# A change to a kernel

A Trainium2 kernel in Tile for eight cores. Each change is traced through the code before it is run; then its result is given, and at the end why.

## The inputs

From the reference program:

~~~python
kernel_name = 'mk_sandwich_d2_jaxref_r8_121982'
~~~

The reference program's inputs, by name, type and shape, before any split over the cores:

~~~text
L0_attn_X: bfloat16 [2, 1024, 128]
L0_attn_W_qkv: bfloat16 [128, 3072]
L0_attn_W_out: bfloat16 [1024, 128]
L0_ffn_norm_weight: bfloat16 [128]
L0_ffn_router_w: bfloat16 [8, 128]
L0_ffn_sw1: bfloat16 [128, 512]
L0_ffn_sb1: bfloat16 [512]
L0_ffn_sw2: bfloat16 [512, 128]
L0_ffn_sb2: bfloat16 [128]
L0_ffn_ew1: bfloat16 [8, 128, 512]
L0_ffn_eb1: bfloat16 [8, 512]
L0_ffn_ew2: bfloat16 [8, 512, 128]
L0_ffn_eb2: bfloat16 [8, 128]
L1_attn_Wq: bfloat16 [2048, 128]
L1_attn_Wk: bfloat16 [2048, 128]
L1_attn_Wv: bfloat16 [2048, 128]
L1_attn_Wo: bfloat16 [128, 2048]
L1_attn_lambda_q1: bfloat16 [8, 128]
L1_attn_lambda_k1: bfloat16 [8, 128]
L1_attn_lambda_q2: bfloat16 [8, 128]
L1_attn_lambda_k2: bfloat16 [8, 128]
L1_attn_rms_scale: bfloat16 [256]
L1_ffn_w1_w: bfloat16 [512, 128]
L1_ffn_w1_s: bfloat16 [512]
L1_ffn_w2_w: bfloat16 [512, 128]
L1_ffn_w2_s: bfloat16 [512]
L1_ffn_h1_w: bfloat16 [512, 512]
L1_ffn_h1_s: bfloat16 [512]
L1_ffn_h2_w: bfloat16 [512, 512]
L1_ffn_h2_s: bfloat16 [512]
L1_ffn_w3_w: bfloat16 [128, 512]
L1_ffn_w3_s: bfloat16 [128]
~~~

## The kernel

This version passes the check below. Parts that the changes do not touch are left out, as marked.

~~~python
import math
import concourse.bass as bass
from concourse import mybir
from concourse.masks import make_identity
AF = mybir.ActivationFunctionType
ALU = mybir.AluOpType
AX = mybir.AxisListType.X
ENG = mybir.EngineType
BF, F16, F32, I32, U32 = (
    mybir.dt.bfloat16,
    mybir.dt.float16,
    mybir.dt.float32,
    mybir.dt.int32,
    mybir.dt.uint32,
# ... lines 15 to 33 left out
def kernel(tc, ins, outs):
    nc = tc.nc
    V, S, G, T = nc.vector, nc.scalar, nc.gpsimd, nc.tensor
    out = outs[0]
    with (
        tc.tile_pool(name="cst", bufs=1) as cst,
        tc.tile_pool(name="ps", bufs=1, space=bass.MemoryType.PSUM) as ps,
    ):
        cur = {}
        def ptile(tag, shape, dt=F32):
            return ps.tile(shape, dt, name="ps" + tag, tag=tag, bufs=2 if tag == "S" else 1)
        def wk(shape, dt, name, **kw):
            return cur["wk"].tile(shape, dt, name=name, **kw)
        def st(shape, dt, name, **kw):
            return cur["st"].tile(shape, dt, name=name, **kw)
# ... lines 49 to 59 left out
        G.memset(rows[:], 0.0)
# ... lines 61 to 82 left out
        for r0, n, src in layout:
            nc.sync.dma_start(out=rows[r0 : r0 + n, :], in_=src)
# ... lines 85 to 110 left out
        G.memset(ones32[:], 1.0)
        bd = cst.tile([128, 128], F32, name="bd")
        G.memset(bd[:], 0.0)
        G.memset(bd[0:64, 0:64], 1.0)
        G.memset(bd[64:128, 64:128], 1.0)
        mhalf = cst.tile([128, 8], F32, name="mhalf")
        G.memset(mhalf[:], -0.5)
        onesb = cst.tile([128, 1], BF, name="onesb")
        G.memset(onesb[:], 1.0)
        iota = cst.tile([128, 8], F32, name="iota")
        for e in range(8):
            G.memset(iota[:, e : e + 1], float(e))
        cbt = [cst.tile([128, 9], F32, name="cbt%d" % r) for r in range(2)]
        for r in range(2):
            G.memset(cbt[r][:, 8:9], 1.0)
        idb = cst.tile([128, 128], BF, name="idb")
        idh = cst.tile([128, 128], F16, name="idh")
        V.tensor_copy(idb[:], id32[:])
        V.tensor_copy(idh[:], id32[:])
        ident = {F32: id32, BF: idb, F16: idh}
# ... lines 131 to 136 left out
        fi = cst.tile([1, 1], I32, name="fi")
        w1T = cst.tile([128, 512], BF, name="w1T")
        w2T = cst.tile([128, 512], BF, name="w2T")
        h1T = cst.tile([128, 4, 512], BF, name="h1T")
# ... lines 141 to 146 stand in the diff
                    if not held.get(t):
                        held[t] = True
                        return t
                yield
        def rel(t):
            held[t] = False
        def rest(n):
            for _ in range(n):
                yield
        def step(side):
            for g in list(side):
                try:
                    next(g)
                except StopIteration:
                    side.remove(g)
        def drain(side):
            while side:
                step(side)
        def run(g):
            res = None
            while True:
                try:
                    next(g)
                except StopIteration as e:
                    return e.value
        anchor = [None]
        def delay(inst):
            if anchor[0] is not None:
                tc.add_manual_dep(inst.ins, anchor[0].ins.name, mybir.DependencyInfo(mybir.DependencyClass.NoSync, mybir.DependencyReason.DATA), reason="exchange latency")
        def exchange(dst, src, pattern, kind):
            with tc.collective(replica_groups=GROUPS, shared_outs=[dst[:]], sems=1) as cc:
                (recv,) = cc.sems
                inc = cc.remote_dma_broadcast_einops(dst[:], src, remote_sem=recv, **{kind: pattern})
                cc.wait_inc(recv, inc, acquire=[dst[:]])
        def network(safe):
# ... lines 182 to 185 left out
            def guard():
                sq = wk([128, 384], BF, "sq", bufs=1)
                acc = wk([128, 2], F32, "sqacc")
                S.activation(sq[:], W[:], AF.Square, accum_out=acc[:, 0:1])
                S.activation(sq[:, 0:128], Wo0[:], AF.Square, accum_out=acc[:, 1:2])
                pg = ptile("E", [128, 2, 128])
# ... lines 192 to 194 left out
                gr = wk([128, 2, 128], BF, "gr", bufs=1)
                V.tensor_tensor(out=gr[:], in0=pg[:], in1=bd[:].unsqueeze(1).to_broadcast([128, 2, 128]), op=ALU.mult)
                pf = ptile("B", [128, 2])
                T.matmul(pf[:], lhsT=ones32[:], rhs=acc[:], start=True, stop=True)
                pm = ptile("O", [128, 2, 128])
# ... lines 200 to 202 left out
                m = wk([128, 128], F32, "gm", bufs=1)
                S.copy(m[:], pm[:, 0, :])
                f2 = wk([128, 2], F32, "f2")
                V.tensor_scalar(out=f2[:], in0=pf[:], scalar1=1e17, scalar2=1.0, op0=ALU.min, op1=ALU.max)
                f1 = wk([128, 1], F32, "f1")
                V.tensor_tensor(out=f1[:], in0=f2[:, 0:1], in1=f2[:, 1:2], op=ALU.mult)
                V.tensor_scalar(out=gF[:], in0=f1[:], scalar1=F16_LIMIT, scalar2=0.0, op0=ALU.is_lt, op1=ALU.add)
                yield
                rs = wk([128, 1], F32, "grs")
                pr = wk([128, 128], F32, "gpr", bufs=1)
                V.scalar_tensor_tensor(out=pr[:], in0=pm[:, 1, :], scalar=1.0, in1=m[:], op0=ALU.mult, op1=ALU.mult, accum_out=rs[:])
                pt = ptile("B", [128, 2])
                T.matmul(pt[:, 0:1], lhsT=bd[:], rhs=rs[:], start=True, stop=True)
                lim = (L0_LIMIT / (SC0 * 128.0)) ** 4
                yield
                V.tensor_scalar(out=gam[:], in0=pt[:, 0:1], scalar1=lim, scalar2=gF[:], op0=ALU.is_lt, op1=ALU.mult)
            if safe:
                Wd = st([128, 384], F32, "W32")
                V.tensor_copy(Wd[:], W[:])
                Wod = st([128, 128], F32, "Wo32")
# ... lines 223 to 225 left out
            mv0 = [st([128, 8, 2], F32, "mv0", tag="mv0%d" % b) for b in range(2)]
            hT, KT, QT, Va = [], [], [], []
            for b in range(2):
                t = "s" if safe else "%d" % b
                hT.append(None)
                KT.append(None)
                QT.append(None)
                Va.append(None)
            def alloc0(b):
                t = "s" if safe else "%d" % b
                hT[b] = st([128, 8, 128], D0, "hT", tag="hT" + t)
                KT[b] = st([128, 8, 128], D0, "KT", tag="KT" + t)
                QT[b] = st([128, 8, 128], D0, "QT", tag="QT" + t)
                Va[b] = st([128, 8, 2, 65], D0, "Va", tag="Va" + t)
                G.memset(Va[b][:, :, :, 64:65], 1.0)
            xc = [st([128, 128], F32, "xc", tag="xc%d" % b) for b in range(2)]
            mu = [st([128, 2], F32, "mu", tag="mu%d" % b) for b in range(2)]
            def scaled(o, i, g, eng):
                if safe:
                    V.tensor_copy(o, i)
                elif eng == "v":
                    V.tensor_scalar(out=o, in0=i, scalar1=g, scalar2=0.0, op0=ALU.mult, op1=ALU.add)
                else:
                    S.activation(o, i, AF.Copy, scale=g)
            def norm0(b, half, fast):
# ... lines 251 to 253 left out
                rs = wk([128, 4], F32, "rs0", bufs=2)
# ... lines 255 to 259 left out
                V.tensor_scalar(out=ve[:], in0=mv0[b][:, sl, 1], scalar1=1e-5, scalar2=0.0, op0=ALU.add, op1=ALU.add)
                G.tensor_tensor(out=rs[:], in0=ve[:], in1=mhalf[:, 0:4], op=ALU.pow)
                return rs
            def apply0(b, half, rs, act):
                h = wk([128, 4, 128], D0, "h0", tag="h0" + sfx, bufs=2)
                nm = wk([128, 4], F32, "nm0", bufs=2)
# ... lines 266 to 268 left out
                for i in range(4):
                    c = 4 * half + i
                    if act and i >= 2:
                        S.activation(h[:, i, :], x[b][:, c, :], AF.Identity, scale=rs[:, i : i + 1], bias=nm[:, i : i + 1])
# ... lines 273 to 275 left out
            def flip0(b, half, h, tag, eng):
                pt = ptile(tag, [128, 4, 128], D0)
                for i in range(4):
                    T.transpose(pt[:, i, :], h[:, i, :], ident[D0][:])
                o = hT[b][:, 4 * half : 4 * half + 4, :]
                if eng == "v":
                    V.tensor_copy(o, pt[:])
                else:
                    S.copy(o, pt[:])
            def proj(b, i, half, dst, g, tag, eng):
                pk = ptile(tag, [128, 4, 128])
                T.matmul(pk[:], lhsT=Wd[:, i:384:3], rhs=hT[b][:, 4 * half : 4 * half + 4, :], start=True, stop=True)
                scaled(dst[:, 4 * half : 4 * half + 4, :], pk[:], g, eng)
# ... lines 289 to 293 left out
            def own(b):
                V.tensor_copy(mu[b][:], mv0[b][:, bass.ds(pid, 1), :].rearrange("p a f -> p (a f)"))
                V.tensor_scalar(out=xc[b][:], in0=x[b][:, bass.ds(pid, 1), :].rearrange("p a f -> p (a f)"), scalar1=mu[b][:, 0:1], scalar2=0.0, op0=ALU.subtract, op1=ALU.add)
            def head(b):
# ... lines 298 to 307 left out
                flip0(b, 0, h0, "A", "v")
                h1 = apply0(b, 1, rs[1], not safe)
                next(gg, None)
                proj(b, 1, 0, KT[b], gF[:], "O", "v")
                proj(b, 0, 0, QT[b], gam[:], "E", "s")
                flip0(b, 1, h1, "B", "v")
                proj(b, 1, 1, KT[b], gF[:], "A", "s")
                vproj(b, 0, "O", "v")
                vproj(b, 1, "E", "v")
            def head_late(b):
                alloc0(b)
                for half in range(2):
                    rs = norm0(b, half, False)
# ... lines 321 to 337 stand in the diff
                own(b)
            def safe_probs(score, scale):
                s = ptile("S", [128, 2, 512])
                for n in range(2):
# ... lines 342 to 345 left out
                V.tensor_scalar(out=nm[:], in0=m[:], scalar1=-scale, scalar2=0.0, op0=ALU.mult, op1=ALU.add)
                e = wk([128, 8, 128], F32, "e")
                S.activation(e[:].rearrange("p a b -> p (a b)"), s[:].rearrange("p a b -> p (a b)"), AF.Exp, scale=scale, bias=nm[:])
                pT = wk([128, 8, 128], F32, "pT")
                for n in range(2):
                    pt = ptile("A", [128, 4, 128])
                    for c in range(4):
                        T.transpose(pt[:, c, :], e[:, 4 * n + c, :], id32[:])
                    V.tensor_copy(pT[:, 4 * n : 4 * n + 4, :], pt[:])
                return pT
            snd, rcv = [None, None], [None, None]
            def send_tile(b):
                snd[b] = st([128, 8, 128], D0, "snd", tag="snds" if safe else "snd%d" % b)
            def normalize(Os):
                On = wk([128, 4, 128], D0, "On", tag="On" + sfx)
                rl = wk([128, 2, 4], F32, "rl0")
                for j in range(2):
                    V.reciprocal(rl[:, j, :], Os[j][:, :, 64])
                for j in range(2):
# ... lines 365 to 371 stand in the diff
                OT = wk([128, 4, 128], D0, "OT", tag="OT" + sfx)
# ... lines 373 to 379 stand in the diff
                if qh == 0:
                    send_tile(b)
                V.tensor_copy(snd[b][:, 4 * qh : 4 * qh + 4, :], po[:])
                rel(t)
                if qh == 1:
                    rcv[b] = st([128, 8, 128], D0, "rcv", tag="rcvs" if safe else "rcv%d" % b)
                    exchange(rcv[b], snd[b][:], "R p S f -> S p R f", "rearrange")
            def l0_safe(b):
                for qh in range(2):
                    Os = [ptile("OE"[j], [128, 4, 65]) for j in range(2)]
# ... lines 390 to 395 left out
                    run(post0(b, qh, normalize(Os)))
            var = [None, None]
            def advance(b, o, eps, dt, name):
                s6 = wk([128, 6], F32, "as6")
                V.bn_stats(s6[:], o)
                junk = wk([128, 128], F32, "junk", bufs=1)
# ... lines 402 to 406 left out
                V.tensor_scalar(out=ve[:], in0=mv[:, 1:2], scalar1=1e-5, scalar2=0.0, op0=ALU.add, op1=ALU.add)
                r = wk([128, 1], F32, "ar")
                G.tensor_tensor(out=r[:], in0=ve[:], in1=mhalf[:, 0:1], op=ALU.pow)
                pv = mu[b][:, 1:2] if var[b] is None else var[b][:]
                vpe = wk([128, 1], F32, "vpe")
                V.tensor_scalar(out=vpe[:], in0=pv, scalar1=eps or 0.0, scalar2=0.0, op0=ALU.add, op1=ALU.add)
                q = wk([128, 1], F32, "aq")
                V.tensor_scalar(out=q[:], in0=mv[:, 1:2], scalar1=r[:], scalar2=cov[:], op0=ALU.mult, op1=ALU.add)
                s = wk([128, 1], F32, "as")
                if eps is not None:
                    v2 = wk([128, 1], F32, "av2")
                    V.tensor_scalar(out=v2[:], in0=q[:], scalar1=r[:], scalar2=vpe[:], op0=ALU.mult, op1=ALU.add)
                    G.tensor_tensor(out=s[:], in0=v2[:], in1=mhalf[:, 0:1], op=ALU.pow)
                t = wk([128, 128], F32, "at")
                V.tensor_scalar(out=t[:], in0=o, scalar1=mv[:, 0:1], scalar2=r[:], op0=ALU.subtract, op1=ALU.mult)
                if eps is None:
                    x4 = wk([128, 128], BF, name)
                    V.scalar_tensor_tensor(out=x4[:], in0=t[:], scalar=mu[b][:, 0:1], in1=xc[b][:], op0=ALU.add, op1=ALU.add)
                    return x4
                xn = wk([128, 128], F32, "xn%d" % b, tag="xn%d" % b, bufs=2)
                V.tensor_tensor(out=xn[:], in0=t[:], in1=xc[b][:], op=ALU.add)
                xc[b] = xn
                vn = wk([128, 1], F32, "vn%d" % b, tag="vn%d" % b, bufs=2)
                V.tensor_scalar(out=vn[:], in0=q[:], scalar1=r[:], scalar2=pv, op0=ALU.mult, op1=ALU.add)
                var[b] = vn
                h = wk([128, 128], dt, name, tag=name + sfx)
                V.tensor_scalar(out=h[:], in0=xn[:], scalar1=s[:], scalar2=0.0, op0=ALU.mult, op1=ALU.add)
                return h
            ag = [None, None]
            src1 = [None, None]
# ... lines 437 to 444 stand in the diff
                    if k == 0:
                        delay(mm)
# ... lines 447 to 453 stand in the diff
                V.tensor_scalar(out=nTb[:], in0=pn[:], scalar1=vec[:, 36:37], scalar2=0.0, op0=ALU.mult, op1=ALU.add)
                nT = wk([128, 128], F32, "nT")
                V.tensor_scalar(out=nT[:], in0=pn[:], scalar1=vec[:, 36:37], scalar2=0.0, op0=ALU.mult, op1=ALU.add)
                rel(t)
                yield
# ... lines 459 to 465 stand in the diff
                    V.tensor_scalar(out=z[:], in0=pl[:], scalar1=-1.0, scalar2=80.0, op0=ALU.mult, op1=ALU.min)
                    rel(t)
                    yield
                    ez = wk([128, 8], F32, "ez")
                    with tc.high_priority():
                        S.activation(ez[:], z[:], AF.Exp)
                    pr = wk([128, 8], F32, "pr")
                    V.tensor_scalar(out=pr[:], in0=ez[:], scalar1=1.0, scalar2=0.0, op0=ALU.add, op1=ALU.add)
# ... lines 474 to 479 left out
                    V.tensor_scalar(out=sm[:], in0=mx[:, 0:1], scalar1=mx[:, 1:2], scalar2=1e-6, op0=ALU.add, op1=ALU.add)
# ... lines 481 to 484 left out
                    ws = wk([128, 2], F32, "ws")
                    V.tensor_scalar(out=ws[:], in0=mx[:, 0:2], scalar1=sm[:], scalar2=0.0, op0=ALU.mult, op1=ALU.add)
                    c2 = wk([128, 8], F32, "c2")
                    V.tensor_scalar(out=c2[:], in0=iota[:], scalar1=ixf[:, 1:2], scalar2=ws[:, 1:2], op0=ALU.is_equal, op1=ALU.mult)
# ... lines 489 to 505 stand in the diff
                        if e in PE_BIAS:
                            T.matmul(ph[:, c, :], lhsT=rows[0:36, :], rhs=idb[0:36, 4 * e + c : 4 * e + c + 1].to_broadcast([36, 128]), start=False, stop=True)
                    hb = wk([128, 4, 128], BF, "hb", tag="hb", bufs=4)
                    if e in PE_BIAS and act():
                        S.activation(hb[:], ph[:], AF.Relu)
                    elif e in PE_BIAS:
                        V.tensor_scalar(out=hb[:], in0=ph[:], scalar1=0.0, scalar2=0.0, op0=ALU.max, op1=ALU.add)
                    else:
                        V.tensor_tensor(out=hb[:], in0=ph[:], in1=nb1[:, 4 * e : 4 * e + 4].unsqueeze(2).to_broadcast([128, 4, 128]), op=ALU.max)
                    hbs[e] = hb
                    rel(t)
                def w2(e):
                    for c in range(4):
                        T.matmul(eo[:, e % 4, :], lhsT=hbs[e][:, c, :], rhs=ew2[:, e, c, :], start=(c == 0), stop=(c == 3 and e < 8))
                    if e == 8:
                        T.matmul(eo[:, 0, :], lhsT=cT[:], rhs=cbias[:], start=False, stop=True)
                def fold(e):
                    na = wk([128, 128], F32, "facc", tag="facc", bufs=3)
                    if e == 0:
                        V.tensor_scalar(out=na[:], in0=eo[:, 0, :], scalar1=cb[:, 0:1], scalar2=0.0, op0=ALU.mult, op1=ALU.add)
                    else:
                        V.scalar_tensor_tensor(out=na[:], in0=eo[:, e % 4, :], scalar=cb[:, e : e + 1], in1=acc[0][:], op0=ALU.mult, op1=ALU.add)
# ... lines 528 to 532 left out
                    if e >= 2:
                        fold(e - 2)
                    yield
                w2(8)
# ... lines 537 to 547 stand in the diff
                rel(t)
                ag[b] = st([128, 8, 258], D1, "ag", tag="ags" if safe else "ag%d" % b)
                exchange(ag[b], src1[b][:], "R p f -> S p R f", "repeat")
            Q1 = [[None] * 4, [None] * 4]
            P = [{}, {}]
# ... lines 553 to 559 stand in the diff
                        T.matmul(pq[:, i, :], lhsT=com["t"][:, m // 2, (m % 2) * 128 : (m % 2) * 128 + 128], rhs=src1[b][:, 130:258], start=True, stop=True)
                    qt = st([128, 4, 128], D1, "q1", tag="q1%d%s" % (mq, "s" if safe else "%d" % b))
                    if mq % 2 or safe:
                        V.tensor_copy(qt[:], pq[:])
                    else:
                        S.copy(qt[:], pq[:])
                    Q1[b][mq] = qt
                    rel(t)
                    yield
            def l1_scores(i):
                b, o, c = i // 16, i // 8 % 2, i % 8
                s = ptile("S", [128, 2, 512])
# ... lines 572 to 574 left out
            def l1_exp(i, s):
                b, o, c = i // 16, i // 8 % 2, i % 8
                pt = cur["pp"].tile([128, 8, 128], BF, name="P", tag="P", bufs=20)
                anchor[0] = S.activation(pt[:].rearrange("p a b -> p (a b)"), s[:].rearrange("p a b -> p (a b)"), AF.Exp, scale=SC1)
                P[b][o, c] = pt
            oacc = [None, None]
            def l1_values(b, o):
# ... lines 582 to 590 stand in the diff
                            pT = safe_probs(lambda s, n: [T.matmul(s[:, n, 128 * k : 128 * k + 128], lhsT=qm, rhs=ag[b][:, 4 * n + k, 130:258], start=True, stop=True) for k in range(4)], SC1)
                        for c in range(8):
                            l = pT[:, c, :] if safe else P[b][o, c][:, 2 * hh + i, :]
                            T.matmul(U[:, i, :], lhsT=l, rhs=ag[b][:, c, 0:129], start=(c == 0), stop=(c == 7))
                        if i == 0:
                            yield
                    rl = wk([128, 2], F32, "rl1")
                    V.reciprocal(rl[:], U[:, :, 128])
                    rl2 = wk([128, 1], F32, "rl2")
                    V.tensor_tensor(out=rl2[:], in0=rl[:, 1:2], in1=com["lam"][:, h : h + 1], op=ALU.mult)
# ... lines 601 to 611 stand in the diff
                UT = wk([128, 4, 128], D1, "UT", tag="UT" + sfx)
# ... lines 613 to 619 stand in the diff
                TU = wk([128, 4, 128], D1, "TU", tag="TU" + sfx)
# ... lines 621 to 627 stand in the diff
                    T.matmul(pm[:, hh : hh + 1], lhsT=TU[:, hh, :], rhs=one, start=True, stop=True)
                ms = wk([128, 4], F32, "ms")
                V.tensor_scalar(out=ms[:], in0=pm[:], scalar1=1.0 / 256.0, scalar2=1e-5, op0=ALU.mult, op1=ALU.add)
# ... lines 631 to 637 stand in the diff
                yield
                yield
                for hh in range(4):
                    na = wk([128, 128], F32, "oacc%d" % b, tag="oacc%d" % b, bufs=2)
                    if oacc[b] is None:
                        V.tensor_scalar(out=na[:], in0=pb[:, hh, :], scalar1=rr[:, hh : hh + 1], scalar2=0.0, op0=ALU.mult, op1=ALU.add)
                    else:
                        V.scalar_tensor_tensor(out=na[:], in0=pb[:, hh, :], scalar=rr[:, hh : hh + 1], in1=oacc[b][:], op0=ALU.mult, op1=ALU.add)
                    oacc[b] = na
                rel(t)
# ... lines 648 to 661 stand in the diff
                yield
                th = wk([128, 4, 128], F32, "th", bufs=1)
                S.activation(th[:], pa[:], AF.Tanh, scale=0.5)
# ... lines 665 to 671 stand in the diff
                yield
                hb = wk([128, 4, 128], BF, "hb1", tag="hb1%d" % b, bufs=1)
                V.scalar_tensor_tensor(out=hb[:], in0=gg[:], scalar=0.5, in1=pc[:], op0=ALU.mult, op1=ALU.mult)
                rel(t)
# ... lines 676 to 691 stand in the diff
                x4 = advance(b, po[:], None, BF, "x4")
                rel(t)
                fin = wk([128, 8, 128], BF, "fin", bufs=1)
                exchange(fin, x4[:], "R p f -> S p R f", "repeat")
                nc.sync.dma_start(out=out[b].rearrange("(r p) f -> p r f", p=128), in_=fin[:])
            def prep_l1():
                cs = st([128, NW], D1, "cs")
                if safe:
                    wq = st([128, 2, 128], F32, "wq32")
                    wk_ = st([128, 2, 128], F32, "wk32")
                    wv = st([128, 2, 128], F32, "wv32")
                    wo = st([128, 256], F32, "wo32")
                    for d, s in ((wq, wq1), (wk_, wk1), (wv, wv1), (wo, wo1)):
# ... lines 705 to 711 stand in the diff
                rsc = wk([128, 2], F32, "rsc")
                V.tensor_scalar(out=rsc[:], in0=vec[:, 62:64], scalar1=1.0 - LAMBDA_INIT, scalar2=0.0, op0=ALU.mult, op1=ALU.add)
                woT = wk([128, 2, 128], D1, "woT", tag="woT" + sfx, bufs=1)
# ... lines 715 to 721 stand in the diff
                for e in range(2):
                    T.matmul(pa[:, 2, :], lhsT=wv[:, e, :], rhs=wv[:, e, :], start=(e == 0), stop=(e == 1))
                for e in range(2):
                    T.matmul(pa[:, 3, :], lhsT=wv[:, e, :], rhs=woT[:, e, :], start=(e == 0), stop=(e == 1))
                V.tensor_copy(cs[:, 256:512], pa[:, 2:4, :].rearrange("p a b -> p (a b)"))
                ll = wk([128, 2], F32, "ll")
                V.tensor_tensor(out=ll[:], in0=vec[:, 64:68:2], in1=vec[:, 65:68:2], op=ALU.mult)
                if safe:
                    V.tensor_copy(cs[:, 0:256], pa[:, 0:2, :].rearrange("p a b -> p (a b)"))
                    G.memset(cs[:, 513:514], 0.0)
                else:
                    a = wk([128, 2, 128], BF, "A", bufs=1)
# ... lines 734 to 740 stand in the diff
                V.tensor_scalar(out=le[:], in0=pl[:], scalar1=38.0, scalar2=0.0, op0=ALU.min, op1=ALU.add)
                rel(t)
                yield
                ex = wk([128, 2], F32, "lex")
                S.activation(ex[:], le[:], AF.Exp)
# ... lines 746 to 752 stand in the diff
                    n1 = wk([128, 2, 128], BF, "N1", bufs=1)
# ... lines 754 to 760 stand in the diff
                    n2 = wk([128, 2, 128], F32, "N2", bufs=1)
                    V.tensor_copy(n2[:], pn2[:])
                    rel(t)
                    rs = wk([128, 2], F32, "grs1")
                    n3 = wk([128, 128], F32, "N3", bufs=1)
                    for m in range(2):
# ... lines 767 to 773 stand in the diff
                    lim = (L1_LIMIT / (128.0 * SC1)) ** 8
                    V.tensor_scalar(out=g1[:], in0=pt[:], scalar1=lim, scalar2=0.0, op0=ALU.is_lt, op1=ALU.add)
                    rel(t)
                    V.tensor_tensor(out=cs[:, 0:256].rearrange("p (a b) -> p a b", a=2), in0=a[:], in1=g1[:].unsqueeze(2).to_broadcast([128, 2, 128]), op=ALU.mult)
# ... lines 778 to 780 left out
                    G.memset(cs[:, 516:520], 0.0)
                com["t"] = st([128, 8, NW], D1, "com")
                exchange(com["t"], cs[:], "R p f -> S p R f", "repeat")
                yield from rest(6)
                lam = st([128, 8], F32, "lam")
                tails = com["t"][:, :, 512:514] if safe else com["t"][:, :, 512:516].bitcast(F32)
                delay(V.tensor_copy(lam[:], tails[:, :, 0]))
                com["lam"] = lam
                if not safe:
                    oks = wk([128, 8], F32, "oks")
                    delay(V.tensor_copy(oks[:], tails[:, :, 1]))
# ... lines 792 to 804 stand in the diff
                V.tensor_copy(vecb[:], pv[:, 0:36])
                V.tensor_scalar(out=nb1[:], in0=vec[:, 0:36], scalar1=-1.0, scalar2=0.0, op0=ALU.mult, op1=ALU.add)
                rel(t)
                yield
            def prep_ffn0():
                z = wk([128, 36, 9], BF, "zb", bufs=1)
                G.memset(z[:], 0.0)
                es = [e for e in range(9) if e not in PE_BIAS]
# ... lines 813 to 819 stand in the diff
                        T.matmul(pb[0:9, :], lhsT=z[:, 4 * e + c, :], rhs=ew2[:, e, c, :], start=(e == es[0] and c == 0), stop=(e == es[-1] and c == 3))
                    yield
                V.tensor_tensor(out=cbias[:], in0=pb[0:9, :], in1=b2[:], op=ALU.add)
                rel(t)
            def prep_ffn1():
                jobs = []
                for n, c0, dst in ((w1n, 45, w1T), (w2n, 49, w2T)):
                    jobs.append(([n[:, c, :] for c in range(4)], [vec[:, c0 + c : c0 + c + 1] for c in range(4)], dst[:]))
                for n, c0, dst in ((h1n, 53, h1T), (h2n, 57, h2T)):
# ... lines 829 to 851 stand in the diff
                    rel(t)
                    yield
            def prep():
# ... lines 855 to 867 stand in the diff
                        run(l1_project(b, o, Un))
                    run(ffn1_b(b, run(ffn1_a(b))))
                return
            side = []
            gap = [False]
            def act():
# ... lines 874 to 882 stand in the diff
                yield from rest(1)
                yield from head_late(1)
            def l0_scores(i):
                b, qh, c = i // 16, i // 8 % 2, i % 8
                s = ptile("S", [128, 2, 512])
# ... lines 888 to 892 left out
            def l0_values(i):
                b, qh, c = i // 16, i // 8 % 2, i % 8
                if c == 0:
                    Os[0] = [ptile("OE"[j], [128, 4, 65]) for j in range(2)]
                for j in range(2):
                    for g in range(4):
                        T.matmul(Os[0][j][:, g, :], lhsT=P[0][i][:, j, g * 128 : (g + 1) * 128], rhs=Va[b][:, c, j, :], start=(c == 0 and g == 0), stop=(c == 7), skip_group_check=True)
                if c == 7:
                    return normalize(Os[0])
            if True:
                head(0)
                side += [tail_q0(), prep()]
                ss = {0: l0_scores(0), 1: l0_scores(1)}
                for i in range(32):
                    pt = cur["pp"].tile([128, 2, 512], BF, name="P", tag="P", bufs=20)
                    anchor[0] = S.activation(pt[:], ss.pop(i)[:], AF.Exp, scale=SC0)
                    P[0][i] = pt
                    if i + 2 < 32:
                        ss[i + 2] = l0_scores(i + 2)
                    if i >= 1:
# ... lines 913 to 925 stand in the diff
                    step(side)
                qs = l1_q(0)
                side.insert(0, qs)
                while Q1[0][3] is None:
                    step(side)
                gap[0] = False
# ... lines 932 to 946 stand in the diff
                        while Q1[1][3] is None:
                            if q1gen is None and ag[1] is not None:
                                q1gen = l1_q(1)
                                side.insert(0, q1gen)
                            step(side)
                        side.append(finish(1))
                    l1_exp(i, ss.pop(i))
                    if i + 2 < 32:
                        ss[i + 2] = l1_scores(i + 2)
                    if q1gen is None and ag[1] is not None:
# ... lines 957 to 968 stand in the diff
                yield from late(b)
        with (
            tc.tile_pool(name="fst", bufs=1) as cur["st"],
            tc.tile_pool(name="fwk", bufs=2) as cur["wk"],
            tc.tile_pool(name="fpp", bufs=1) as cur["pp"],
        ):
            network(False)
        held.clear()
        v = nc.values_load(fi[0:1, 0:1], min_val=0, max_val=1)
        with tc.If(v != 0):
            with (
                tc.tile_pool(name="sst", bufs=1) as cur["st"],
                tc.tile_pool(name="swk", bufs=1) as cur["wk"],
            ):
                network(True)
~~~

## The check

Each version is built for the chip and then run in the instruction-level simulator with its race detector on. The run must end, and the outputs must be finite and agree with the reference within bounds. A version can fail by a data race, a semaphore race, a deadlock, NaN or inf, wrong values, a read of memory that it has not written, or a refusal by the build. The simulator fills memory that was never written with NaN and refuses most reads of bytes that still belong to an earlier tile. Tile gives a tile its slot at its first write; tiles of one tag take their slots in the order in which the code first writes them, while other ready work may be reordered; a deadlock over slots is found when the kernel is built.

## Change 1, to the kernel above

~~~diff
--- before.py
+++ after.py
@@ -141,6 +141,7 @@
         h2T = cst.tile([128, 4, 512], BF, name="h2T")
         w3T = cst.tile([128, 4, 128], BF, name="w3T")
         held = {}
+        side_tags = ["A", "B"]
         def acq(*tags):
             while True:
                 for t in tags:
@@ -321,17 +322,17 @@
                     yield from rest(2)
                     h = apply0(b, half, rs, False)
                     yield
-                    t = yield from acq("A", "B")
+                    t = yield from acq(*side_tags)
                     flip0(b, half, h, t, "v")
                     rel(t)
                     yield
                 for half in range(2):
                     for i, dst, g in ((1, KT[b], gF), (0, QT[b], gam)):
-                        t = yield from acq("A", "B")
+                        t = yield from acq(*side_tags)
                         proj(b, i, half, dst, g[:], t, "v")
                         rel(t)
                         yield
-                    t = yield from acq("A", "B")
+                    t = yield from acq(*side_tags)
                     vproj(b, half, t, "v")
                     rel(t)
                     yield
@@ -365,7 +366,7 @@
                     V.tensor_tensor(out=On[:, :, 64 * j : 64 * j + 64], in0=Os[j][:, :, 0:64], in1=rl[:, j, :].unsqueeze(2).to_broadcast([128, 4, 64]), op=ALU.mult)
                 return On
             def post0(b, qh, On):
-                t = yield from acq("A", "B")
+                t = yield from acq(*side_tags)
                 pt = ptile(t, [128, 4, 128], D0)
                 for g in range(4):
                     T.transpose(pt[:, g, :], On[:, g, :], ident[D0][:])
@@ -373,7 +374,7 @@
                 V.tensor_copy(OT[:], pt[:])
                 rel(t)
                 yield
-                t = yield from acq("A", "B")
+                t = yield from acq(*side_tags)
                 po = ptile(t, [128, 4, 128])
                 for g in range(4):
                     T.matmul(po[:, g, :], lhsT=OT[:, g, :], rhs=Wod[:], start=True, stop=True)
@@ -437,8 +438,8 @@
             for b in range(2):
                 src1[b] = st([128, 258], D1, "src1", tag="src1%d" % b)
                 G.memset(src1[b][:, 128:130], 1.0)
-            def ffn0(b, phtags, eotag, act, lat):
-                t = yield from acq("A", "B")
+            def ffn0(b, act, lat):
+                t = yield from acq(*side_tags)
                 pf = ptile(t, [128, 128])
                 for k in range(8):
                     mm = T.matmul(pf[:], lhsT=ident[D0][:], rhs=rcv[b][:, k, :], start=(k == 0), stop=(k == 7))
@@ -447,7 +448,7 @@
                 n = advance(b, pf[:], 1e-13, F32, "n0")
                 rel(t)
                 yield from rest(lat)
-                t = yield from acq("A", "B")
+                t = yield from acq(*side_tags)
                 pn = ptile(t, [128, 128])
                 T.transpose(pn[:], n[:], id32[:])
                 nTb = wk([128, 128], BF, "nTb")
@@ -459,7 +460,7 @@
                 cb = cbt[b]
                 cT = wk([9, 128], F32, "cT")
                 def router():
-                    t = yield from acq(*phtags)
+                    t = yield from acq(*side_tags)
                     pl = ptile(t, [128, 8])
                     T.matmul(pl[:], lhsT=nT[:], rhs=vec[:, 37:45], start=True, stop=True)
                     z = wk([128, 8], F32, "z")
@@ -489,17 +490,17 @@
                     V.tensor_scalar(out=cb[:, 0:8], in0=iota[:], scalar1=ixf[:, 0:1], scalar2=ws[:, 0:1], op0=ALU.is_equal, op1=ALU.mult)
                     V.tensor_tensor(out=cb[:, 0:8], in0=cb[:, 0:8], in1=c2[:], op=ALU.add)
                     yield
-                    t = yield from acq(*phtags)
+                    t = yield from acq(*side_tags)
                     pc = ptile(t, [128, 128])
                     T.transpose(pc[0:9, :], cb[:], id32[:])
                     V.tensor_copy(cT[:], pc[0:9, :])
                     rel(t)
                 yield from router()
-                t = yield from acq(eotag)
-                eo = ptile(t, [128, 4, 128])
+                te = yield from acq(*reversed(side_tags))
+                eo = ptile(te, [128, 4, 128])
                 hbs, acc = {}, [None]
                 def w1(e):
-                    t = yield from acq(*phtags)
+                    t = yield from acq(*side_tags)
                     ph = ptile(t, [128, 4, 128])
                     for c in range(4):
                         T.matmul(ph[:, c, :], lhsT=ew1[:, e, c * 128 : (c + 1) * 128], rhs=nTb[:], start=True, stop=e not in PE_BIAS)
@@ -537,11 +538,11 @@
                 fold(7)
                 yield
                 fold(8)
-                rel(eotag)
+                rel(te)
                 h = advance(b, acc[0][:], 1e-5, D1, "h2")
                 V.tensor_copy(src1[b][:, 0:128], h[:])
                 yield from rest(lat)
-                t = yield from acq("A", "B")
+                t = yield from acq(*side_tags)
                 pt = ptile(t, [128, 128], D1)
                 T.transpose(pt[:], h[:], ident[D1][:])
                 V.tensor_copy(src1[b][:, 130:258], pt[:])
@@ -553,7 +554,7 @@
             com = {}
             def l1_q(b):
                 for mq in range(4):
-                    t = yield from acq("A", "B")
+                    t = yield from acq(*side_tags)
                     pq = ptile(t, [128, 4, 128])
                     for i in range(4):
                         m = 4 * mq + i
@@ -582,9 +583,8 @@
                 Un = wk([128, 4, 128], D1, "Un", tag="Un" + sfx)
                 for hh in range(4):
                     h = 4 * o + hh
-                    t = "OE"[h % 2]
-                    assert not held.get(t)
-                    U = ptile(t, [128, 2, 129])
+                    tu = yield from acq("O", "E")
+                    U = ptile(tu, [128, 2, 129])
                     for i in range(2):
                         if safe:
                             qm = Q1[b][h // 2][:, (2 * h + i) % 4, :]
@@ -601,11 +601,12 @@
                     u2 = wk([128, 128], F32, "u2")
                     V.tensor_scalar(out=u2[:], in0=U[:, 1, 0:128], scalar1=rl2[:], scalar2=0.0, op0=ALU.mult, op1=ALU.add)
                     V.scalar_tensor_tensor(out=Un[:, hh, :], in0=U[:, 0, 0:128], scalar=rl[:, 0:1], in1=u2[:], op0=ALU.mult, op1=ALU.subtract)
+                    rel(tu)
                     yield
                 return Un
             def l1_project(b, o, Un):
                 cm = com["t"]
-                t = yield from acq("A", "B")
+                t = yield from acq(*side_tags)
                 pt = ptile(t, [128, 4, 128], D1)
                 for hh in range(4):
                     T.transpose(pt[:, hh, :], Un[:, hh, :], ident[D1][:])
@@ -613,7 +614,7 @@
                 V.tensor_copy(UT[:], pt[:])
                 rel(t)
                 yield
-                t = yield from acq("A", "B")
+                t = yield from acq(*side_tags)
                 pg = ptile(t, [128, 4, 128])
                 for hh in range(4):
                     T.matmul(pg[:, hh, :], lhsT=cm[:, 4 * o + hh, 256:384], rhs=UT[:, hh, :], start=True, stop=True)
@@ -621,7 +622,7 @@
                 V.tensor_tensor(out=TU[:], in0=pg[:], in1=UT[:], op=ALU.mult)
                 rel(t)
                 yield
-                t = yield from acq("A", "B")
+                t = yield from acq(*side_tags)
                 pm = ptile(t, [128, 4])
                 one = ones32[:, 0:1] if safe else onesb[:]
                 for hh in range(4):
@@ -631,7 +632,7 @@
                 rel(t)
                 rr = wk([128, 4], F32, "rr")
                 G.tensor_tensor(out=rr[:], in0=ms[:], in1=mhalf[:, 0:4], op=ALU.pow)
-                t = yield from acq("A", "B")
+                t = yield from acq(*side_tags)
                 pb = ptile(t, [128, 4, 128])
                 for hh in range(4):
                     T.matmul(pb[:, hh, :], lhsT=UT[:, hh, :], rhs=cm[:, 4 * o + hh, 384:512], start=True, stop=True)
@@ -648,14 +649,14 @@
             def ffn1_a(b):
                 h3 = advance(b, oacc[b][:], 1e-5, BF, "h3")
                 yield from rest(4)
-                t = yield from acq("A", "B")
+                t = yield from acq(*side_tags)
                 pt = ptile(t, [128, 128], BF)
                 T.transpose(pt[:], h3[:], idb[:])
                 h3T = wk([128, 128], BF, "h3T")
                 V.tensor_copy(h3T[:], pt[:])
                 rel(t)
                 yield
-                ta = yield from acq("A", "B")
+                ta = yield from acq(*side_tags)
                 pa = ptile(ta, [128, 4, 128])
                 for c in range(4):
                     T.matmul(pa[:, c, :], lhsT=w1T[:, c * 128 : (c + 1) * 128], rhs=h3T[:], start=True, stop=True)
@@ -665,7 +666,7 @@
                 gg = wk([128, 4, 128], F32, "gg", bufs=1)
                 V.scalar_tensor_tensor(out=gg[:], in0=th[:], scalar=1.0, in1=pa[:], op0=ALU.add, op1=ALU.mult)
                 rel(ta)
-                t = yield from acq("A", "B")
+                t = yield from acq(*side_tags)
                 pc = ptile(t, [128, 4, 128])
                 for c in range(4):
                     T.matmul(pc[:, c, :], lhsT=w2T[:, c * 128 : (c + 1) * 128], rhs=h3T[:], start=True, stop=True)
@@ -676,16 +677,16 @@
                 return hb
             def ffn1_b(b, hb):
                 for wT in (h1T, h2T):
-                    t = yield from acq("A", "B")
+                    t = yield from acq(*side_tags)
                     pa = ptile(t, [128, 4, 128])
                     for oc in range(4):
                         for ic in range(4):
                             T.matmul(pa[:, oc, :], lhsT=wT[:, ic, oc * 128 : (oc + 1) * 128], rhs=hb[:, ic, :], start=(ic == 0), stop=(ic == 3))
                     hb = wk([128, 4, 128], BF, "hb2")
-                    S.activation(hb[:], pa[:], AF.Gelu)
-                    rel(t)
-                    yield
-                t = yield from acq("A", "B")
+                    delay(S.activation(hb[:], pa[:], AF.Gelu))
+                    rel(t)
+                    yield
+                t = yield from acq(*side_tags)
                 po = ptile(t, [128, 128])
                 for ic in range(4):
                     T.matmul(po[:], lhsT=hb[:, ic, :], rhs=w3T[:, ic, :], start=(ic == 0), stop=(ic == 3))
@@ -705,7 +706,7 @@
                         V.tensor_copy(d[:], s[:])
                 else:
                     wq, wk_, wv, wo = wq1, wk1, wv1, wo1
-                t = yield from acq("A", "B")
+                t = yield from acq(*side_tags)
                 pw = ptile(t, [128, 2, 128], D1)
                 for e in range(2):
                     T.transpose(pw[:, e, :], wo[:, e * 128 : (e + 1) * 128], ident[D1][:])
@@ -715,7 +716,7 @@
                 V.tensor_tensor(out=woT[:], in0=pw[:], in1=rsc[:].unsqueeze(2).to_broadcast([128, 2, 128]), op=ALU.mult)
                 rel(t)
                 yield
-                t = yield from acq("A", "B")
+                t = yield from acq(*side_tags)
                 pa = ptile(t, [128, 4, 128])
                 for m in range(2):
                     T.matmul(pa[:, m, :], lhsT=wq[:, m, :], rhs=wk_[:, m, :], start=True, stop=True)
@@ -734,7 +735,7 @@
                     V.tensor_scalar(out=a[:], in0=pa[:, 0:2, :], scalar1=500.0, scalar2=-500.0, op0=ALU.min, op1=ALU.max)
                 rel(t)
                 yield
-                t = yield from acq("A", "B")
+                t = yield from acq(*side_tags)
                 pl = ptile(t, [128, 2])
                 T.matmul(pl[:], lhsT=ones32[:], rhs=ll[:], start=True, stop=True)
                 le = wk([128, 2], F32, "le")
@@ -746,7 +747,7 @@
                 tail = cs[:, 512:514] if safe else cs[:, 512:516].bitcast(F32)
                 V.tensor_scalar(out=tail[:, 0:1], in0=ex[:, 0:1], scalar1=ex[:, 1:2], scalar2=LAMBDA_INIT, op0=ALU.subtract, op1=ALU.add)
                 if not safe:
-                    t = yield from acq("A", "B")
+                    t = yield from acq(*side_tags)
                     pn = ptile(t, [128, 2, 128])
                     for m in range(2):
                         T.matmul(pn[:, m, :], lhsT=a[:, m, :], rhs=a[:, m, :], start=True, stop=True)
@@ -754,7 +755,7 @@
                     V.tensor_copy(n1[:], pn[:])
                     rel(t)
                     yield
-                    t = yield from acq("A", "B")
+                    t = yield from acq(*side_tags)
                     pn2 = ptile(t, [128, 2, 128])
                     for m in range(2):
                         T.matmul(pn2[:, m, :], lhsT=n1[:, m, :], rhs=n1[:, m, :], start=True, stop=True)
@@ -767,7 +768,7 @@
                         V.scalar_tensor_tensor(out=n3[:], in0=n2[:, m, :], scalar=1.0, in1=n2[:, m, :], op0=ALU.mult, op1=ALU.mult, accum_out=rs[:, m : m + 1])
                     yield
                     yield
-                    t = yield from acq("A", "B")
+                    t = yield from acq(*side_tags)
                     pt = ptile(t, [128, 2])
                     T.matmul(pt[:], lhsT=ones32[:], rhs=rs[:], start=True, stop=True)
                     g1 = wk([128, 2], F32, "g1")
@@ -792,13 +793,13 @@
                     om = wk([128, 1], F32, "om")
                     V.tensor_reduce(out=om[:], in_=oks[:], axis=AX, op=ALU.min)
                     yield
-                    t = yield from acq("A", "B")
+                    t = yield from acq(*side_tags)
                     pt = ptile(t, [128, 2])
                     T.matmul(pt[0:1, 0:1], lhsT=om[:], rhs=ones32[:, 0:1], start=True, stop=True)
                     V.tensor_scalar(out=fi[:], in0=pt[0:1, 0:1], scalar1=127.5, scalar2=0.0, op0=ALU.is_lt, op1=ALU.add)
                     rel(t)
             def prep_vec():
-                t = yield from acq("A", "B")
+                t = yield from acq(*side_tags)
                 pv = ptile(t, [128, 128], BF)
                 T.transpose(pv[:], rows[:], idb[:])
                 V.tensor_copy(vec[:], pv[:, 0:68])
@@ -813,7 +814,7 @@
                 for e in es:
                     G.tensor_copy(z[:, 4 * e : 4 * e + 4, e], vecb[:, 4 * e : 4 * e + 4])
                 yield
-                t = yield from acq("A", "B")
+                t = yield from acq(*side_tags)
                 pb = ptile(t, [128, 128])
                 for e in es:
                     for c in range(4):
@@ -829,23 +830,14 @@
                     for oc in range(4):
                         jobs.append(([n[:, oc, 128 * c : 128 * c + 128] for c in range(4)], [vec[:, c0 + oc : c0 + oc + 1]], dst[:, :, oc * 128 : (oc + 1) * 128]))
                 jobs.append(([w3n[:, 128 * c : 128 * c + 128] for c in range(4)], [vec[:, 61:62]], w3T[:]))
-                scs = []
                 for blocks, scale, dst in jobs:
-                    sc = st([128, 4, 128], BF, "wsc", tag="wsc%d" % len(scs))
-                    if len(scale) == 1:
-                        src = blocks[0]
-                        for c in range(4):
-                            G.tensor_scalar(out=sc[:, c, :], in0=blocks[c], scalar1=scale[0], scalar2=0.0, op0=ALU.mult, op1=ALU.add)
-                    else:
-                        for c in range(4):
-                            G.tensor_scalar(out=sc[:, c, :], in0=blocks[c], scalar1=scale[c], scalar2=0.0, op0=ALU.mult, op1=ALU.add)
-                    scs.append(sc)
-                yield
-                for k, (_, _, dst) in enumerate(jobs):
-                    t = yield from acq("A", "B")
+                    sc = wk([128, 4, 128], BF, "wsc", bufs=3)
+                    for c in range(4):
+                        V.tensor_scalar(out=sc[:, c, :], in0=blocks[c], scalar1=scale[c % len(scale)], scalar2=0.0, op0=ALU.mult, op1=ALU.add)
+                    t = yield from acq(*side_tags)
                     pt = ptile(t, [128, 4, 128], BF)
                     for c in range(4):
-                        T.transpose(pt[:, c, :], scs[k][:, c, :], idb[:])
+                        T.transpose(pt[:, c, :], sc[:, c, :], idb[:])
                     if len(dst.shape) == 2:
                         dst = dst.rearrange("p (a b) -> p a b", a=4)
                     V.tensor_copy(dst, pt[:])
@@ -855,13 +847,14 @@
                 yield from prep_vec()
                 yield from prep_l1()
             if safe:
+                side_tags[:] = ["A", "B", "E", "O"]
                 anchor[0] = None
                 for b in range(2):
                     run(head_late(b)) if b else (head(b), proj(b, 0, 1, QT[b], gam[:], "A", "v"), own(b))
                     l0_safe(b)
                     if b == 0:
                         run(prep_l1())
-                    run(ffn0(b, ("A", "E"), "B", lambda: False, 0))
+                    run(ffn0(b, lambda: False, 0))
                     run(l1_q(b))
                     for o in range(2):
                         Un = run(l1_values(b, o))
@@ -874,9 +867,9 @@
                 return gap[0]
             def late(b):
                 yield from rest(4)
-                yield from ffn0(b, ("A", "E") if gap[0] else ("A",), "B", act, 4)
+                yield from ffn0(b, act, 4)
             def tail_q0():
-                t = yield from acq("A", "B")
+                t = yield from acq(*side_tags)
                 proj(0, 0, 1, QT[0], gam[:], t, "v")
                 rel(t)
                 own(0)
@@ -913,13 +906,13 @@
                         On = l0_values(i - 1)
                         if On is not None:
                             side.append(chain0(i - 1, On) if False else post_then((i - 1) // 16, (i - 1) // 8 % 2, On, post0, late))
-                    if i == 8:
+                    if i == 17:
                         side.append(prep_ffn0())
                     step(side)
                 On = l0_values(31)
                 gap[0] = True
                 side.insert(0, post_then(1, 1, On, post0, late))
-                held["O"] = held["E"] = False
+                side_tags[:] = ["A", "O", "E", "B"]
                 side.append(prep_ffn1())
                 P[0].clear()
                 while ag[0] is None:
@@ -932,15 +925,23 @@
                 vals, done = [], []
                 ss = {0: l1_scores(0), 1: l1_scores(1)}
                 q1gen = None
+                exps_done = [False]
+                left = [2, 2]
+                def project(b, o, Un):
+                    yield from l1_project(b, o, Un)
+                    left[b] -= 1
                 def finish(b):
-                    Us = []
                     for o in range(2):
                         while (o, 7) not in P[b]:
                             yield
                         Un = yield from l1_values(b, o)
-                        side.append(l1_project(b, o, Un))
-                    while len(P[b]) < 16 or any(True for _ in ()):
+                        side.insert(0, project(b, o, Un))
+                    while left[b]:
                         yield
+                    hb = yield from ffn1_a(b)
+                    while not exps_done[0]:
+                        yield
+                    yield from ffn1_b(b, hb)
                 side.append(finish(0))
                 for i in range(32):
                     if i == 14:
@@ -957,12 +958,8 @@
                         q1gen = l1_q(1)
                         side.insert(0, q1gen)
                     step(side)
-                gap[0] = True
+                exps_done[0] = True
                 drain(side)
-                f0 = run(ffn1_a(0))
-                run(ffn1_b(0, f0))
-                f1 = run(ffn1_a(1))
-                run(ffn1_b(1, f1))
         def post_then(b, qh, On, post0, late):
             yield from post0(b, qh, On)
             if qh == 1:
~~~

### Trace

1. Hunks in order.
- `side_tags = ["A", "B"]`: a mutable list beside `held`.
- head_late, post0, ffn0, l1_q, l1_project, ffn1_a, ffn1_b, prep_*: `acq("A", "B")` becomes `acq(*side_tags)`.
- ffn0 loses `phtags`/`eotag`; `eo` takes `acq(*reversed(side_tags))` and ends with `rel(te)`.
- l1_values acquires from "O","E" as `tu`, with `rel(tu)`.
- ffn1_b: Gelu is wrapped in `delay`.
- prep_ffn1: eleven `wsc%d` tiles in `st` become `wsc` in `wk`, bufs=3; scaling moves from gpsimd to vector.
- safe: four side tags; new ffn0 call.
- prep_ffn0 starts at i == 17 instead of 8.
- After L0, `side_tags[:] = ["A", "O", "E", "B"]` replaces the clearing of O and E.
- L1: `project`, `left`, `exps_done`; ffn1_a/ffn1_b move into `finish`.

2. PSUM space. Tags A, B, O, E have one buffer each. S is `[128, 2, 512]` F32, 4 KiB or two banks, with two buffers. That is 4 + 4 = 8 banks, and the Trainium skill gives 8 banks per partition. The change adds no tag, and `pf`, `eo` and `U` are each at most 2 KiB: `U` is 2·129·4 = 1032 bytes. Space is unchanged.

3. Can a side generator take O or E while L0 accumulates there? `l0_values` writes `ptile("OE"[j], ...)` without acquiring. During that loop `side_tags` is A, B, so acq cannot return O or E. The list is extended after `On = l0_values(31)`, whose normalize has already been traced reading both Os. `acq(*side_tags)` expands the list at each call, so a generator already waiting merely keeps the older pair. In L1, `l1_scores` takes S and `l1_values` takes `acq("O", "E")` with a matching `rel(tu)` after the last read of U. No printed user of O or E there bypasses `held`. Closed.

4. Tag exhaustion, two-tag phase. ffn0(0) holds `te` over many steps; prep_ffn0 holds its `pb` tag over its expert loop. Suppose prep_ffn0 has A and ffn0 has B: w1 waits for A, but prep_ffn0 needs no other tag and reaches `rel(t)`. w1 itself acquires and releases with no yield between. Printed prep_l1, post0, head_late sections release before yielding. So nothing waits in a ring.

5. Four-tag phase. Holders over yields are te(0), te(1), `tu`, `pb` in l1_project, and `ta` in ffn1_a, which alone then wants a second tag. The code steps until `ag[0]` is set before L1, so te(0) is gone by then. `finish(1)` is appended only after `Q1[1][3]` exists, so te(1) is gone before tu(1). For one b, `tu` and `ta` are sequential. A full house such as tu(1), ta(0) and project pb's still contains tu and pb, which need no further tag and finish. Two ffn1_a waiting together hold only two tags of four. No Python-level hang.

6. prep_ffn0 nine trips later: does `w2(8)`, reading `cbias`, get traced first? On for batch 0, qh=1 comes at i=16, when post_then is appended. Step 16 does the first half of post0, 17 the second and the exchange, then `rest(4)` reaches 21. The `pf` matmuls are at 21, `rest(lat)` with lat=4 reaches 25, `nT` follows at 25, the router about 26 to 28, and w1(0) about 28. prep_ffn0 takes its first step at 17, a tag at 18, then one yield per expert outside PE_BIAS, at most nine: `cbias` is written by about 27. w2(8) comes only after the nine-expert loop, about 37. If ffn0 is slowed by a held tag, the read moves later. If prep_ffn0 cannot get a tag, only te can hold one long, leaving the other, and w1 releases it within a step. `vecb` comes from prep_vec, at the start of `prep`. Closed.

7. prep_ffn1. Before: four scales for w1n/w2n, one otherwise. Now `scale[c % len(scale)]` picks index c for length 4 and 0 for length 1: the same products. VectorE takes SBUF bf16 data and a `[128, 1]` pointer scalar, which the Trainium skill on scalar operands permits at its own dtype. All four slices of `sc` are written before `T.transpose(pt[:, c, :], sc[:, c, :], idb[:])`. Each tile's reads precede the next tile in the code, so three slots rotate freely. SBUF falls from 11 to 3 KiB here.

8. ffn1_a(0) now runs inside side steps; are `w1T`, `w2T` traced by then? prep_ffn1 has 2 + 8 + 1 = 11 jobs, one per step when a tag is free, and starts after L0. finish(0) is appended after `ag[0]` and `Q1[0][3]` exist, then needs two l1_values of about eight steps each, with P from exps 7 and 15. w1T and w2T are the first two jobs. h1T, h2T, w3T are wanted after the last exp. Writers come first.

9. `finish` and `left`. `side.insert(0, project(...))` happens while `step` walks `list(side)`, a copy; the project starts at the next step. `left = [2, 2]` falls once per project, so `while left[b]` ends after both contributions to `oacc[b]`. Each update of oacc reads the previous tile within one step, so interleaving keeps the sum. `exps_done[0] = True` precedes `drain(side)`, so finish(0) is not left waiting.

10. Does the Gelu delay make a cycle? ffn1_b waits for exps_done, so `anchor[0]` is exp 31. Exp 31 needs a P slot (bufs=20), that of exp 11 in (0,1), freed by l1_values(0,1). Those matmuls depend on `ag`, P and U, not on Gelu. In safe mode `anchor[0] = None`, so `delay` does nothing. Its argument has the same form as the instruction stored in anchor. Closed.

11. Could exp 20 wait for P(0,0) while its readers wait on it? l1_values(0,0) is traced about trips 8 to 15. U's bank may have hosted ffn0(1), whose matmul is anchored to an already traced exp. No dependence reaches forward to exp 20.

12. Work tiles with overlapping lifetimes. `th` and `gg` are bufs=1: ffn1_a(0) precedes ffn1_a(1) by roughly the eight-step l1_values plus a project, and `gg` is consumed a step after writing. `Un`, `UT`, `TU` at bufs=2: Un(1,0) needs project(0,0), long done. `facc` at bufs=3 holds two running sums plus one new if the ffn0s overlap; `hb` at bufs=4 suffices for short pipelines. Lines 528 to 532 are left out, so the exact hb lead is unseen. `fin` is traced with its exchange and output DMA in one step.

13. Safe run. `held.clear()` precedes it. `te` is O by reversal, w1 gets A; l0_safe uses O and E while only post0 runs, which gets A. `safe_probs` uses A unheld, while l1_values holds O. ffn1_a takes A then B. All `run` calls terminate, and `w1T` and the rest already sit in `cst`.

14. Weighing. No certain fault emerged. The riskiest new access is w2(8) reading `cbias` after prep_ffn0 moved to i == 17, closed by `V.tensor_tensor(out=cbias[:], ...)` tracing at least ten steps earlier. The remaining risk is a slot deadlock in the new interleaving. The forecast is a pass.

Verdict before the run: it passes the check (chance of passing: 82 in 100).

### Result

The version passed the check.

## Why change 1 passed

A near version read memory that it had not written, or went out of bounds:

~~~text
concourse.bass_interp.WorkerFailure: Worker process crashed during simulation: 1 (exit code 1), 3 (exit code 1), 4 (exit code 1), 5 (exit code 1), 6 (exit code 1), 7 (exit code 1), 8 (exit code 1)
Worker 1 raised RuntimeError: Attempt to read data for sbuf tensor cbias_191 (id: 38) accessed memory that's uninitialized
(The other workers' errors are in this exception's `raised`, and on stderr.)
~~~

From that version to this one:

~~~diff
--- before.py
+++ after.py
@@ -907,4 +907,6 @@
                         if On is not None:
                             side.append(chain0(i - 1, On) if False else post_then((i - 1) // 16, (i - 1) // 8 % 2, On, post0, late))
+                    if i == 17:
+                        side.append(prep_ffn0())
                     step(side)
                 On = l0_values(31)
@@ -912,5 +914,4 @@
                 side.insert(0, post_then(1, 1, On, post0, late))
                 side_tags[:] = ["A", "O", "E", "B"]
-                side.append(prep_ffn0())
                 side.append(prep_ffn1())
                 P[0].clear()
~~~

The order most easily broken is `w2(8)` of batch 0 reading `cbias` in `T.matmul(eo[:, 0, :], lhsT=cT[:], rhs=cbias[:], ...)`. `cbias` is written only at the end of `prep_ffn0`. `acq` arbitrates tags and does not order these two generators, so the writer must come first in the code order in which the generators are stepped.

`if i == 17: side.append(prep_ffn0())` ensures that. It makes its first step at trip 17 and takes its tag at about 18. After at most nine experts, one yield each, it writes `cbias` by about 27. Batch 0's `post_then` enters at trip 16. Its `pf` matmuls come at about 21 and its first expert at about 28, so `w2(8)` falls at about 37. Part of the expert loop is left out, so these steps are approximate.

The near version appended `prep_ffn0()` after all 32 L0 steps, which puts its write up to step 42. The loop `while ag[0] is None` meanwhile steps batch 0 through `w2(8)`. The message says `cbias_191` was read uninitialized. That matmul is the only reader of `cbias` in the printed lines. The rule, that memory must be written before it is read, comes from the check and the message. The base kernel was protected by its start at `i == 8`.

On a chip. No chip run of this version is shown, and a pass in the simulator leaves that open.

The trace in hindsight. The forecast was right. Step 6 decided it: write by about 27, read at about 37. It rests partly on the left-out expert-loop lines.

Step 5 is false in "`ta` in ffn1_a, which alone then wants a second tag". `rel(ta)` stands before the next `acq`, so a waiting `ffn1_a` holds no tag, and two of them waiting together hold none rather than two. It is `te(0)` or `te(1)` that is held while `w1` acquires another tag. Its list of holders also omits the `pc` tag in `ffn1_a`, held over a yield. The conclusion survives. The wait for `Q1[1][3]` at `i == 14` ends only after `te(1)` is released, and `ffn1_a(0)` needs exp 15, so `ta(0)` and `te(1)` are never held together. While `te(1)` is held, batch 0 holds over a yield at most one `tu` or one `pb`, which needs no further tag, so `w1` finds a free one of the four.

Step 13 is false in "ffn1_a takes A then B": each tag is released before the next `acq`, so it takes A each time. Nothing in the verdict turns on it.

The result settles for this run the doubts about slot deadlock and the unseen `hb` lead.

To carry over. When a change moves where a generator that fills a shared buffer is started among interleaved generators, count steps to its last write and to the first read, because a tag arbiter such as `acq` does not order them.
